# A change to a kernel

A Trainium2 kernel in raw Bass for eight cores. Each change is traced through the code before it is run; then its result is given, and at the end why.

## The inputs

From the reference program:

~~~python
kernel_name = 'mk_seq_postln_d1_jaxref_2048_d8f579'
~~~

The reference program's inputs, by name, type and shape, before any split over the cores:

~~~text
L0_attn_x: float32 [2, 4096, 2048]
L0_attn_wq_down: float32 [1536, 2048]
L0_attn_wq_up: float32 [2048, 1536]
L0_attn_wq_rope: float32 [1024, 1536]
L0_attn_q_norm_w: float32 [1536]
L0_attn_wkv_down: float32 [512, 2048]
L0_attn_kv_norm_w: float32 [512]
L0_attn_wkv_up: float32 [4096, 512]
L0_attn_wk_rope: float32 [64, 2048]
L0_attn_wo: float32 [2048, 2048]
L0_ffn_router_weight: float32 [8, 2048]
L0_ffn_sh_gate: float32 [8192, 2048]
L0_ffn_sh_up: float32 [8192, 2048]
L0_ffn_sh_down: float32 [2048, 8192]
L0_ffn_r_gate: float32 [1024, 2048]
L0_ffn_r_up: float32 [1024, 2048]
L0_ffn_r_down: float32 [2048, 1024]
~~~

## The kernel

This version passes the check below. Parts that the changes do not touch are left out, as marked.

~~~python
import numpy as np
import ml_dtypes
from contextlib import ExitStack
import concourse.bass as bass
import concourse.mybir as mybir
from concourse.bass_utils import run_bass_kernel_spmd
F32 = mybir.dt.float32
BF16 = mybir.dt.bfloat16
AX = mybir.AxisListType.X
AF = mybir.ActivationFunctionType
ALU = mybir.AluOpType
NH, DN, DR, DV = 16, 128, 64, 128
QR, KVR, D = 1536, 512, 2048
S = 4096
TOK = 1024
EPS_RMS, EPS_LN = 1e-6, 1e-5
SCALE = float(1.0 / np.sqrt(DN + DR))
PI = float(np.pi)
LN1E4 = float(np.log(10000.0))
NDC = D // 128
NRC = QR // 128
NKC = KVR // 128
NGI = 72
NGR = NGI // 8
class Sem:
    __slots__ = ("h", "n")
    def __init__(self, nc, st, name):
        self.h = st.enter_context(nc.semaphore(name))
        self.n = 0
    def inc(self, inst, k=1):
        inst.then_inc(self.h, k)
        self.n += k
    def wait(self, eng):
        if self.n:
            eng.wait_ge(self.h, self.n)
class Tokens:
    def __init__(self, nc, st):
        self.nc, self.st = nc, st
        self.held = {}
    def counter(self, name):
        return Sem(self.nc, self.st, name)
    def done(self, sem_, inst, k=1):
        sem_.inc(inst, k)
        return (sem_, sem_.n)
    def need(self, eng, *tokens):
        for tok in tokens:
            if tok is None:
                continue
            key = (id(eng), id(tok[0]))
# ... lines 50 to 86 stand in the diff
    d_wo = [tk.counter(f"d_wo{i}") for i in range(4)]
    d_tr = [tk.counter(f"d_tr{i}") for i in range(2)]
    d_gu = [tk.counter(f"d_gu{i}") for i in range(4)]
    d_wd = [tk.counter(f"d_wd{i}") for i in range(4)]
    d_rw = [tk.counter(f"d_rw{i}") for i in range(2)]
    d_out = tk.counter("d_out")
    def pe(inst):
        return done(c_pe, inst)
    def act(inst):
        return done(c_act, inst)
# ... lines 97 to 109 stand in the diff
        k = n_pd[0] % 4
        n_pd[0] += 1
        need(ten, pd_free[k])
        return k
    def row_stats(i, db, after):
        need(vec, after)
        return dve(vec.bn_stats(
            stats[:, i * 24 + db * 6:i * 24 + db * 6 + 6],
            xtile(i, db * 512, db * 512 + 512)))
# ... lines 119 to 132 left out
    wo_used = [None] * 4
# ... lines 134 to 137 left out
    def x1_tile(i, after):
        t = row_norm(i, after)
        s = i % 2
        need(vec, tr_done[s])
        t2 = dve(vec.tensor_scalar(stg[s][:], xtile(i), mv[:, 2 * i:2 * i + 1],
                                   rst[:, i:i + 1], ALU.subtract, ALU.mult))
        need(syn, t2)
        tr_done[s] = done(d_tr[s], syn.dma_start(
            x1T3[:, :, i * 128:(i + 1) * 128], stg[s][:], transpose=True), 16)
        x1T_in[i] = tr_done[s]
        need(sca, t, t2)
# ... lines 149 to 185 stand in the diff
             else wd_used[u - 4])
        wd_in[u] = done(d_wd[u % 4], gps.dma_start(wd(u), wdn[u]), 16)
    for gi in range(4):
        load_gu(gi)
# ... lines 190 to 197 stand in the diff
    def gate_up(gi, tt):
        w = n_step[0] % 2
        n_step[0] += 1
        need(ten, gu_in[gi], *x1T_in[tt * 4:tt * 4 + 4])
        wt = gu(gi)
        toks = []
        for half, (bank_, free) in enumerate(((pg[w], pg_free),
                                              (pu[w], pu_free))):
# ... lines 206 to 226 stand in the diff
        b = g % 2
        k = next_pd()
        need(ten, wd_in[g * 4 + db], h_in[(g, i // 4)])
        wt = wd(g * 4 + db)
        for ic in range(8):
            o = b * 8192 + ic * TOK + i * 128
            mm = ten.matmul(pd[k], OH[:, o:o + 128],
# ... lines 234 to 239 left out
        xd = xtile(i, db * 512, db * 512 + 512)
# ... lines 241 to 247 left out
        for db in range(4):
# ... lines 249 to 254 left out
    def load_rw(r):
        if r >= 16:
            return
        e, half = r // 2, r % 2
        need(syn, rw_used[half], tr_done[half])
        src = rw[e:e + 1, half * 1024:half * 1024 + 1024]
        rw_in[half] = done(d_rw[half], syn.dma_start(
            rwt[half], src.partition_broadcast(128)), 16)
    def logits_part(n):
        r, i = n // 8, n % 8
        e, half = r // 2, r % 2
# ... lines 266 to 272 stand in the diff
            ALU.mult, ALU.mult, accum_out=dst))
        pd_free[2 * (n % 2)] = pd_free[2 * (n % 2) + 1] = t
        rw_used[half] = t
# ... lines 276 to 310 stand in the diff
        if tt == 1 and gi + 4 < NGI:
            load_gu(gi + 4)
        if (gi, tt) == (1, 1):
            load_rw(0)
            load_rw(1)
        for _ in range(5 - tt if gi >= 2 else 0):
            if n_lg < N_LG:
                logits_part(n_lg)
                n_lg += 1
        if (gi, tt) == (15, 1):
            while n_lg < N_LG:
                logits_part(n_lg)
                n_lg += 1
            comb()
            down(0)
        if tt == 1 and gi >= 16 and gi % 8 == 0:
            down(gi // 8 - 1)
    g = NGR - 1
    for i in range(NT):
        for db in range(4):
# ... lines 331 to 333 left out
        t = act(sca.activation(xtile(i), xtile(i), AF.Identity,
                               bias=nmr[:, i:i + 1], scale=rst[:, i:i + 1]))
# ... lines 336 to 339 left out
def build_nc():
    nc = bass.Bass("TRN2", target_bir_lowering=False)
    ten, vec, sca, gps, syn = nc.tensor, nc.vector, nc.scalar, nc.gpsimd, nc.sync
    def din(name, shape):
        return nc.dram_tensor(name, shape, F32, kind="ExternalInput").ap()
# ... lines 345 to 349 left out
    qnw = din("qnw", [128, NRC])
    wkd = din("wkd", [D, KVR])
    knw = din("knw", [128, NKC])
    wku = din("wku", [KVR, NH * 256])
    wkr = din("wkr", [D, DR])
    xr = din("xr", [TOK, D])
    wo_ = din("wo", [4, 128, NH * 512])
    rw = din("rw", [8, D])
    wgu = din("wgu", [NGI, 128, 2 * NDC * 128])
    wdn = din("wdn", [NGR * 4, 128, 8 * 512])
    msk = din("msk", [128, 512])
    pos = din("pos", [1, TOK])
# ... lines 362 to 368 stand in the diff
            return Sem(nc, st, name)
        def sb(name, shape, dt):
            return st.enter_context(nc.sbuf_tensor(name, shape, dt))
        def ps(name, shape):
            return st.enter_context(nc.psum_tensor(name, shape, F32))
        ident_f = sb("ident_f", [128, 128], F32)
        iota_t = sb("iota_t", [128, 128], F32)
        ones_r = sb("ones_r", [1, 128], F32)
# ... lines 377 to 383 stand in the diff
        qnw_sb = sb("qnw_sb", [128, NRC], F32)
        knw_sb = sb("knw_sb", [128, NKC], F32)
        negpi = sb("negpi", [128, 1], F32)
        bar_s = sb("bar_s", [1, 4], F32)
        s_init = sem("s_init")
        s_hw = sem("s_hw")
        s_bar = sem("s_bar")
        s_spill = sem("s_spill")
        def barrier():
            vec.tensor_copy(bar_s[:, 0:1], bar_s[:, 1:2]).then_inc(s_bar.h, 1)
            sca.activation(bar_s[:, 2:3], bar_s[:, 1:2],
                           AF.Copy).then_inc(s_bar.h, 1)
            for e in (ten, gps, syn):
                e.nop().then_inc(s_bar.h, 1)
            s_bar.n += 5
            for e in (ten, vec, sca, gps, syn):
                e.wait_ge(s_bar.h, s_bar.n)
# ... lines 401 to 403 left out
        def psem(kind="c"):
            p = _pool[kind]
            if _pool_i[kind] >= len(p):
                p.append(Sem(nc, st, f"pool_{kind}{len(p)}"))
            s_ = p[_pool_i[kind]]
            _pool_i[kind] += 1
            return s_
        def pswd():
            return psem("sw")
# ... lines 413 to 420 stand in the diff
                            allow_small_or_imprecise_dtypes=True))
        s_init.inc(gps.memset(ones_r[:], 1.0))
        s_init.inc(gps.memset(ones_br[:], 1.0))
# ... lines 424 to 429 left out
        s_init.inc(gps.iota(ifq[:], [[0, 1]], channel_multiplier=1,
                            allow_small_or_imprecise_dtypes=True))
# ... lines 432 to 448 left out
        s_tb = sem("s_tb")
# ... lines 450 to 523 left out
        with ExitStack() as stA:
            def sbA(name, shape, dt):
                return stA.enter_context(nc.sbuf_tensor(name, shape, dt))
# ... lines 527 to 553 left out
            s_wuf = [psem() for i in range(3)]
            s_wrf = [psem() for i in range(2)]
            s_mmA = psem()
            s_evA = [psem(), psem()]
            s_sqA = [psem(), psem()]
            s_stA = psem()
            s_nrm = psem()
            s_stgn = [psem(), psem()]
            s_ppe = [psem(), psem()]
            s_rope = psem()
# ... lines 564 to 571 left out
            def load_wu(i_):
                sl = i_ % 3
                s_wuf[sl].wait(gps)
# ... lines 575 to 577 left out
            def load_wr(g4):
                sl = g4 % 2
                s_wrf[sl].wait(gps)
# ... lines 581 to 649 left out
            for h in range(NH):
                sl = h % 3
                for tt in range(2):
                    u = tt % 2
                    s_stgn[u].wait(ten)
                    s_wu[sl].wait(ten)
# ... lines 656 to 664 left out
                    eng_sem = s_wuf[sl] if tt == 1 else s_mmA
# ... lines 666 to 668 left out
                    s_stgn[u].wait(syn)
# ... lines 670 to 675 left out
            for g4 in range(4):
                sl = g4 % 2
                for half, dst in ((0, qpe_e), (1, qpe_o)):
                    u = 0
                    s_ppe[u].wait(ten)
                    s_wr[sl].wait(ten)
# ... lines 682 to 694 left out
                    eng_sem = s_wrf[sl] if half == 1 else s_mmA
# ... lines 696 to 731 left out
            for se in (s_stgn[0], s_stgn[1]):
                se.wait(syn)
            s_spq.wait(gps)
# ... lines 735 to 743 stand in the diff
            cosk_all = sbB("cosk_all", [32, S], F32)
            sink_all = sbB("sink_all", [32, S], F32)
            poskb = sbB("poskb", [1, 512], F32)
# ... lines 747 to 764 left out
            def kpos(c):
                s_tb.wait(gps)
                s_tb.inc(gps.iota(poskb[:], [[1, 512]], base=c * 512,
                                  channel_multiplier=0,
                                  allow_small_or_imprecise_dtypes=True))
# ... lines 770 to 772 left out
            s_xkf = [psem() for i in range(3)]
            s_mmB = psem()
            s_evB = [psem(), psem()]
            s_sqB = [psem(), psem()]
            s_stB = psem()
            s_nrmB = psem()
            s_krB = psem()
            s_ropeB = psem()
            s_krdma = psem()
# ... lines 782 to 788 left out
            def load_xk(kb):
                sl = kb % 3
                s_xkf[sl].wait(gps)
# ... lines 792 to 796 left out
            def emit_kv_norm(j):
                p = j % 2
                s_sqB[(NKC - 1) % 2].wait(vec)
# ... lines 800 to 833 left out
            for kb in range(8):
                sl = kb % 3
                for rc in range(NKC):
# ... lines 837 to 839 left out
                    s_xk[sl].wait(ten)
# ... lines 841 to 880 left out
                s_xkf[sl].wait(sca)
# ... lines 882 to 889 left out
                vec.wait_ge(s_tb.h, tb_done[kb])
# ... lines 891 to 906 left out
                s_ropeB.wait(syn)
# ... lines 908 to 911 left out
                                  krs[:, 512:1024])
                s_krdma.inc(i, 16)
            s_krdma.wait(syn)
# ... lines 915 to 1206 stand in the diff
    return np.concatenate([h * 64 + p for h in range(nh)])
def _qrope_perm():
    idx = []
# ... lines 1210 to 1224 left out
def _gate_up(gate, up):
    def blocks(w):
# ... lines 1227 to 1233 left out
    wgu = np.concatenate([
        _gate_up(f32("ffn_sh_gate"), f32("ffn_sh_up")),
        _gate_up(f32("ffn_r_gate"), f32("ffn_r_up"))]).reshape(NGI, 128, -1)
    wdn = np.concatenate([f32("ffn_sh_down"), f32("ffn_r_down")], axis=1)
    wdn = wdn.reshape(4, 512, NGR, 8, 128).transpose(2, 0, 4, 3, 1)
# ... lines 1239 to 1255 left out
    for core in range(8):
# ... lines 1257 to 1271 left out
    res = run_bass_kernel_spmd(nc, in_maps, core_ids=list(range(8)))
    full = np.zeros((2, S, D), dtype=np.float32)
    for core in range(8):
# ... lines 1275 to 1277 left out
~~~

## The check

Each version is built for the chip and then run in the instruction-level simulator with its race detector on. The run must end, and the outputs must be finite and agree with the reference within bounds. A version can fail by a data race, a semaphore race, a deadlock, NaN or inf, wrong values, a read of memory that it has not written, or a refusal by the build. The simulator fills memory that was never written with NaN and refuses most reads of bytes that still belong to an earlier tile. The race detector takes semaphore waits and drains, with what follows from them, as order. Queue order serves between TensorE's matmuls and transposes, except in the row-tile case below; on another engine it does not order a compute instruction's write after an earlier compute instruction's read, whatever the distance. It also counts as data races, when nothing orders them, two engines on one PSUM bank and 32-partition quadrant, reads included; two matmuls from different row tiles of one tiling mode into one bank and quadrant; and two Pool instructions in which different Q7 cores both read or both write the same 16 partitions, the cores being counted from each operand's start partition. A wait on an engine's compute instruction covers its earlier compute instructions. Most reads of SBUF or PSUM bytes last written under another tensor's name are refused, padding included.

## Change 1, to the kernel above

~~~diff
--- before.py
+++ after.py
@@ -50,37 +50,319 @@
             if self.held.get(key, 0) < tok[1]:
                 self.held[key] = tok[1]
                 eng.wait_ge(tok[0].h, tok[1])
-def emit_tail(nc, st, xr, wo_, rw, wgu, wdn, out_, osp, o_tokens):
+def emit_attn(nc, tk, at, PS, kvc, kr, qspn, qspp, wku, msk, OH):
     ten, vec, sca, gps, syn = nc.tensor, nc.vector, nc.scalar, nc.gpsimd, nc.sync
-    tk = Tokens(nc, st)
+    need, done = tk.need, tk.done
+    V2 = [at(f"V2_{i}", [128, 2 * S], BF16, 72 + 16 * i) for i in range(2)]
+    NKB = 12
+    KB = at("KB", [128, NKB * 512], BF16, 104)
+    wkg = [at(f"wkgC{i}", [128, NKC * 512], BF16, 116 + 4 * i)
+           for i in range(2)]
+    PtB = at("PtB", [128, 32 * 512], BF16, 124)
+    PtA = at("PtA", [128, 16 * 512], BF16, 156)
+    NP = 10
+    P = [at(f"P{i}", [128, 1024], BF16, 172 + 2 * i) for i in range(NP)]
+    qn = [at(f"qnC{i}", [128, TOK], BF16, 192 + 2 * i) for i in range(2)]
+    qp = [at(f"qpC{i}", [128, TOK], BF16, 196 + 2 * i) for i in range(2)]
+    idb = at("idb", [128, 128], BF16, 200)
+    mskb = at("mskb", [128, 512], BF16, 200.25)
+    nbm = at("nbm", [128, 40], F32, 201.25)
+    nm = at("nm", [128, 40], F32, 201.5)
+    ssum = at("ssum", [128, 40], F32, 201.75)
+    fs = at("fs", [128, 40], F32, 202)
+    tot = at("tot", [128, 16], F32, 202.25)
+    rt = at("rt", [128, 16], F32, 202.375)
+    jnk = at("jnk", [128, 8], F32, 202.5)
+    idi = at("idi", [128, 128], F32, 172)
+    c_pe, c_act, c_dve, c_pool = (tk.counter(f"a_{e}")
+                                  for e in ("pe", "act", "dve", "pool"))
+    d_msk = tk.counter("d_msk")
+    d_q = [tk.counter(f"d_q{i}") for i in range(2)]
+    d_wk = [tk.counter(f"d_wk{i}") for i in range(2)]
+    d_tp = [tk.counter(f"d_tp{t}") for t in range(9)]
+    def pe(inst):
+        return done(c_pe, inst)
+    def act(inst):
+        return done(c_act, inst)
+    def dve(inst):
+        return done(c_dve, inst)
+    def pool(inst):
+        return done(c_pool, inst)
+    blocks = []
+    for t in range(8, 0, -1):
+        for off in range(0, t * 512, 1024):
+            blocks.append((t, off, min(1024, t * 512 - off)))
+    NB = len(blocks)
+    cols_of = {t: [b for b in range(NB) if blocks[b][0] == t]
+               for t in range(1, 9)}
+    msk_in = done(d_msk, gps.dma_start(mskb[:], msk), 16)
+    t = pool(gps.iota(idi[:], [[1, 128]], channel_multiplier=-1,
+                      allow_small_or_imprecise_dtypes=True))
+    need(vec, t)
+    idb_in = dve(vec.tensor_scalar(idb[:], idi[:], 0.0, 1.0, ALU.is_equal,
+                                   ALU.mult))
+    need(gps, t)
+    for i in range(2):
+        pool(gps.memset(qp[i][64:128, :], 0.0))
+    zero_in = pool(gps.memset(kr[64:128, :], 0.0))
+    wku_r = wku.rearrange("(c p) o -> p c o", p=128)
+    wk_in, wk_used = {}, {}
+    q_in, s_end = {}, {}
+    k_in, v_in = {}, {}
+    s_free = [None] * 3
+    f_free = [None] * 2
+    p_free = [None] * NP
+    p_held = [0] * NP
+    to_turn = []
+    pt_in = {}
+    pv_used = {}
+    o_in = {}
+    n_blk = [0]
+    def load_wk(g):
+        need(gps, wk_used.get(g - 2))
+        wk_in[g] = done(d_wk[g % 2], gps.dma_start(
+            wkg[g % 2][:].rearrange("p (c o) -> p c o", c=NKC),
+            wku_r[:, :, g * 512:(g + 1) * 512]), 16)
+    def load_q(h):
+        u = h % 2
+        need(syn, s_end.get(h - 2))
+        done(d_q[u], syn.dma_start(qn[u][:], qspn[h]), 16)
+        q_in[h] = done(d_q[u], syn.dma_start(qp[u][0:64, :], qspp[h]), 16)
+    def fbank(f):
+        return PS[:, 3072 + f * 512:3584 + f * 512]
+    def kslot(h, blk):
+        n = (h * 8 + 7 - blk) % NKB
+        return KB[:, n * 512:(n + 1) * 512]
+    def evict(on_act, dst, src, tok):
+        if on_act:
+            need(sca, tok)
+            return act(sca.activation(dst, src, AF.Copy))
+        need(vec, tok)
+        return dve(vec.tensor_copy(dst, src))
+    def k_job(h, j, f, on_act):
+        g, hh, blk = h // 2, h % 2, 7 - j
+        need(ten, f_free[f], wk_in[g])
+        for rc in range(NKC):
+            mm = ten.matmul(
+                fbank(f), wkg[g % 2][:, rc * 512 + hh * 128:
+                                     rc * 512 + hh * 128 + 128],
+                kvc[:, rc * S + blk * 512:rc * S + blk * 512 + 512],
+                start=(rc == 0), stop=(rc == NKC - 1))
+        wk_used[g] = pe(mm)
+        f_free[f] = k_in[h] = evict(on_act, kslot(h, blk), fbank(f),
+                                    wk_used[g])
+    def v_job(g, i, f, on_act):
+        need(ten, f_free[f], wk_in[g])
+        for kc in (2 * i, 2 * i + 1):
+            for rc in range(NKC):
+                mm = ten.matmul(
+                    fbank(f)[:, (kc % 2) * 256:(kc % 2) * 256 + 256],
+                    kvc[:, rc * S + kc * 128:rc * S + kc * 128 + 128],
+                    wkg[g % 2][:, rc * 512 + 256:rc * 512 + 512],
+                    start=(rc == 0), stop=(rc == NKC - 1))
+        wk_used[g] = pe(mm)
+        f_free[f] = evict(on_act, V2[g % 2][:, i * 512:(i + 1) * 512],
+                          fbank(f), wk_used[g])
+        v_in.setdefault(g, {})[on_act] = f_free[f]
+    def pv_chunk(h, t0, c):
+        Pt = PtA if t0 == 1 else PtB
+        lo = max(t0, c + 1) - t0
+        if c == 0:
+            need(ten, f_free[0], *v_in[h // 2].values(),
+                 *(pt_in[(h, t)] for t in range(t0, t0 + 4)))
+        for kc in range(4 * c, 4 * c + 4):
+            mm = ten.matmul(
+                fbank(0)[:, lo * 128:512],
+                V2[(h // 2) % 2][:, kc * 256 + (h % 2) * 128:
+                                 kc * 256 + (h % 2) * 128 + 128],
+                Pt[:, kc * 512 + lo * 128:kc * 512 + 512],
+                start=(kc == 0), stop=(kc == 4 * t0 + 11))
+        pv_used[(h, t0, c)] = pe(mm)
+        if c == t0 + 2:
+            o = h * TOK + (t0 - 1) * 128
+            f_free[0] = o_in[(h, t0)] = evict(
+                False, OH[:, o:o + 512], fbank(0), pv_used[(h, t0, c)])
+    def col(a, h, b, e=1):
+        o = (h % 2) * NB + b
+        return a[:, o:o + e]
+    sum_in = {}
+    fs_in = {}
+    ring_of = {}
+    def s_block(h, b):
+        t, off, w = blocks[b]
+        n = n_blk[0]
+        n_blk[0] += 1
+        w3, pr = n % 3, n % NP
+        assert p_free[pr] is not p_held[pr]
+        p_held[pr] = p_free[pr]
+        ring_of[(h, b)] = pr
+        B = PS[:, w3 * 1024:w3 * 1024 + w]
+        q0 = (t - 1) * 128
+        if b == 0:
+            need(ten, q_in[h], k_in[h], idb_in, zero_in, msk_in)
+        need(ten, s_free[w3])
+        for so in range(0, w, 512):
+            ko = off + so
+            diag = ko == (t - 1) * 512
+            ten.matmul(B[:, so:so + 512], qn[h % 2][:, q0:q0 + 128],
+                       kslot(h, ko // 512), start=True, stop=False)
+            mm = ten.matmul(B[:, so:so + 512], qp[h % 2][:, q0:q0 + 128],
+                            kr[:, ko:ko + 512], start=False, stop=not diag)
+            if diag:
+                mm = ten.matmul(B[:, so:so + 512], idb[:], mskb[:],
+                                start=False, stop=True)
+        s_in = s_end[h] = pe(mm)
+        need(vec, s_in)
+        m_in = dve(vec.tensor_reduce(col(nbm, h, b), B, axis=AX, op=ALU.max,
+                                     negate=True))
+        need(vec, m_in)
+        if off == 0:
+            nm_in = dve(vec.tensor_scalar(col(nm, h, b), col(nbm, h, b),
+                                          SCALE, 0.0, ALU.mult, ALU.add))
+        else:
+            nm_in = dve(vec.tensor_scalar(
+                col(nm, h, b), col(nbm, h, b), SCALE, col(nm, h, b - 1),
+                ALU.mult, ALU.min))
+        need(sca, s_in, nm_in, p_free[pr])
+        s_free[w3] = sum_in[(h, b)] = act(sca.activation(
+            P[pr][:, 0:w], B, AF.Exp, bias=col(nm, h, b), scale=SCALE,
+            accum_out=col(ssum, h, b)))
+        bs = cols_of[t]
+        if b == bs[-1] and len(bs) > 1:
+            fs_in[(h, t)] = act(sca.activation(
+                col(fs, h, bs[0], len(bs)), col(nm, h, bs[0], len(bs)),
+                AF.Exp, bias=col(nm, h, b), scale=-1.0))
+    def finish(h, t):
+        bs = cols_of[t]
+        o = (h % 2) * 8 + t - 1
+        r = rt[:, o:o + 1]
+        if len(bs) > 1:
+            need(vec, sum_in[(h, bs[-1])], fs_in[(h, t)])
+            tt = dve(vec.scalar_tensor_tensor(
+                jnk[:, 0:len(bs)], col(fs, h, bs[0], len(bs)), 1.0,
+                col(ssum, h, bs[0], len(bs)), ALU.mult, ALU.mult,
+                accum_out=tot[:, o:o + 1]))
+            need(vec, tt)
+            r_in = dve(vec.reciprocal(r, tot[:, o:o + 1]))
+        else:
+            need(vec, sum_in[(h, bs[0])])
+            r_in = dve(vec.reciprocal(r, col(ssum, h, bs[0])))
+        for b in bs:
+            w = blocks[b][2]
+            pr = ring_of[(h, b)]
+            need(gps, r_in)
+            p_in = pool(gps.tensor_scalar(
+                P[pr][:, 0:w], P[pr][:, 0:w], r,
+                col(fs, h, b) if len(bs) > 1 else 1.0, ALU.mult, ALU.mult))
+            to_turn.append((h, b, pr, p_in))
+    def turn_blocks():
+        while to_turn:
+            h, b, pr, p_in = to_turn[0]
+            t, off, w = blocks[b]
+            t0 = 1 if t < 5 else 5
+            freed = (h - 1, t0, (off + w) // 512 - 1)
+            if h > 0 and freed not in pv_used:
+                return
+            to_turn.pop(0)
+            Pt = (PtA if t < 5 else PtB)[:].rearrange("k (c q) -> k c q",
+                                                      q=512)
+            need(syn, p_in, pv_used.get(freed))
+            pt_in[(h, t)] = done(d_tp[t], syn.dma_start(
+                Pt[:, off // 128:(off + w) // 128,
+                   (t - t0) * 128:(t - t0) * 128 + 128],
+                P[pr][:, 0:w].rearrange("q (c k) -> q c k", k=128),
+                transpose=True), 16)
+            if b == cols_of[t][-1]:
+                for i in cols_of[t]:
+                    p_free[ring_of[(h, i)]] = pt_in[(h, t)]
+    load_q(0)
+    load_q(1)
+    load_wk(0)
+    load_wk(1)
+    for j in range(8):
+        k_job(0, j, j % 2, j % 2 == 0)
+    for i in range(16):
+        v_job(0, i, i % 2, i % 2 == 0)
+    for h in range(NH):
+        jobs = []
+        last = h == NH - 1
+        if h > 0:
+            sp = 8 if last else 15
+            jobs += [(sp * c / 8, pv_chunk, (h - 1, 5, c)) for c in range(8)]
+            jobs += [(sp + 1.5 + 1.2 * c, pv_chunk, (h - 1, 1, c))
+                     for c in range(4)]
+        if not last:
+            for j, p in enumerate((3, 7, 10.5, 14, 17, 20, 24.5, 28.5)):
+                jobs.append((p, k_job, (h + 1, j, 1, True)))
+        g = h // 2 + 1
+        if g < NH // 2:
+            for i in range(8):
+                jobs.append((22 + 1.75 * i, v_job,
+                             (g, 8 * (h % 2) + i, 0 if i % 2 else 1,
+                              i % 4 == 3)))
+        jobs.sort(key=lambda x: x[0])
+        unit = 0
+        late = []
+        for b in range(NB):
+            while jobs and jobs[0][0] <= unit:
+                _, fn, a = jobs.pop(0)
+                fn(*a)
+            s_block(h, b)
+            t, off, w = blocks[b]
+            unit += w // 512
+            if late and late[0][0] <= b:
+                finish(h, late.pop(0)[1])
+            turn_blocks()
+            if b == cols_of[t][-1]:
+                late.append((b + 2, t))
+            if b == 3 and h >= 1 and h + 1 < NH:
+                load_q(h + 1)
+            if b == 8 and h % 2 == 1 and h // 2 + 2 < NH // 2:
+                load_wk(h // 2 + 2)
+        for _, fn, a in jobs:
+            fn(*a)
+        for _, t in late:
+            finish(h, t)
+        turn_blocks()
+        if h == NH - 2:
+            yield {"kv_used": wk_used[NH // 2 - 1], "s14": s_end[h],
+                   "pv13": pv_used[(h - 1, 1, 3)]}
+    for c in range(8):
+        pv_chunk(NH - 1, 5, c)
+    res = {"pvb": {c: pv_used[(NH - 1, 5, c)] for c in range(8)},
+           "ob": o_in[(NH - 1, 5)], "s15": s_end[NH - 1],
+           "s_free": s_free, "f_free": f_free}
+    yield res
+    for c in range(4):
+        pv_chunk(NH - 1, 1, c)
+    res["pva"] = pv_used[(NH - 1, 1, 3)]
+    res["oa"] = o_in[(NH - 1, 1)]
+    yield res
+def emit_tail(nc, tk, at, PS, xr, wo_, rw, wgu, wdn, out_, OH, attn):
+    ten, vec, sca, gps, syn = nc.tensor, nc.vector, nc.scalar, nc.gpsimd, nc.sync
     need, done = tk.need, tk.done
     NT = TOK // 128
-    def sb(name, shape, dt):
-        return st.enter_context(nc.sbuf_tensor(name, shape, dt))
-    xs = sb("xs", [128, NT * D], F32)
-    OH = sb("OH", [128, NH * TOK], BF16)
-    x1T = sb("x1T", [128, NDC * TOK], BF16)
-    W = sb("W", [128, 32768], BF16)
-    stg = [sb(f"stg{i}", [128, D], BF16) for i in range(2)]
-    gs = [sb(f"gs{i}", [128, 512], BF16) for i in range(2)]
-    stats = sb("stats", [128, NT * 24], F32)
-    mv = sb("mv", [128, NT * 2], F32)
-    sdv = sb("sdv", [128, NT], F32)
-    rst = sb("rst", [128, NT], F32)
-    nmr = sb("nmr", [128, NT], F32)
-    lg = sb("lg", [128, NT * 8], F32)
-    lgh = sb("lgh", [128, NT * 8], F32)
-    tmk = sb("tmk", [128, NT * 8], F32)
-    m1 = sb("m1", [128, NT], F32)
-    m2 = sb("m2", [128, NT], F32)
-    cmb = sb("cmb", [128, NT], F32)
+    xs = [at(f"xs{i}", [128, D], F32, o) for i, o in
+          enumerate((104, 144, 152, 160, 112, 120, 128, 136))]
+    x1T = at("x1T", [128, NDC * TOK], BF16, 168)
+    W0 = at("W0", [128, 16384], BF16, 0)
+    W1 = at("W1", [128, 16384], BF16, 72)
+    stg = [at(f"stg{i}", [128, D], BF16, 32 + 4 * i) for i in range(2)]
     rwt = [stg[i][:].bitcast(F32) for i in range(2)]
-    def bank(name):
-        return st.enter_context(nc.psum_tensor(name, [128, 512], F32))
-    pg = [bank(f"pg{i}") for i in range(2)]
-    pu = [bank(f"pu{i}") for i in range(2)]
-    pd4 = st.enter_context(nc.psum_tensor("pd4", [128, 2048], F32))
-    pd = [pd4[:, k * 512:(k + 1) * 512] for k in range(4)]
+    gs = [at(f"gs{i}", [128, 512], BF16, 200 + i) for i in range(2)]
+    small = at("small", [128, 448], F32, 202.75)
+    names = (("stats", 24), ("mv", 2), ("sdv", 1), ("rst", 1), ("nmr", 1),
+             ("lg", 8), ("lgh", 8), ("tmk", 8), ("m1", 1), ("m2", 1),
+             ("cmb", 1))
+    part, o = {}, 0
+    for name, k in names:
+        part[name] = small[:, o:o + k * NT]
+        o += k * NT
+    stats, mv, sdv, rst, nmr, lg, lgh, tmk, m1, m2, cmb = (
+        part[name] for name, _ in names)
+    pg = [PS[:, 2048 + k * 512:2560 + k * 512] for k in range(2)]
+    pu = [PS[:, 3072 + k * 512:3584 + k * 512] for k in range(2)]
+    pd = [PS[:, k * 512:(k + 1) * 512] for k in range(4)]
     c_pe, c_act, c_dve = (tk.counter(f"c_{e}") for e in ("pe", "act", "dve"))
     d_xs = [tk.counter(f"d_xs{i}") for i in range(NT)]
     d_o = tk.counter("d_o")
@@ -97,13 +379,7 @@
     def dve(inst):
         return done(c_dve, inst)
     def xtile(i, a=0, b=D):
-        return xs[:, i * D + a:i * D + b]
-    need(syn, *o_tokens)
-    o_in = done(d_o, syn.dma_start(OH[:], osp), 16)
-    wo_in = [done(d_wo[db], gps.dma_start(W[:, db * 8192:(db + 1) * 8192],
-                                          wo_[db]), 16) for db in range(4)]
-    xs_in = [done(d_xs[i], syn.dma_start(xtile(i), xr[i * 128:(i + 1) * 128, :]),
-                  16) for i in range(NT)]
+        return xs[i][:, a:b]
     pd_free = [None] * 4
     n_pd = [0]
     def next_pd():
@@ -149,37 +425,76 @@
         x1_in[i] = act(sca.activation(xtile(i), xtile(i), AF.Identity,
                                       bias=nmr[:, i:i + 1],
                                       scale=rst[:, i:i + 1]))
-    need(ten, o_in)
-    for db in range(4):
+    def wo_slab(db):
+        return (W0 if db < 2 else W1)[:, db % 2 * 8192:db % 2 * 8192 + 8192]
+    wo_in, xs_in = {}, {}
+    def load_wo(db, *after):
+        need(gps, *after)
+        wo_in[db] = done(d_wo[db], gps.dma_start(wo_slab(db), wo_[db]), 16)
+    def load_x(eng, i, *after):
+        need(eng, *after)
+        xs_in[i] = done(d_xs[i], eng.dma_start(
+            xtile(i), xr[i * 128:(i + 1) * 128, :]), 16)
+    def project(i, db):
         need(ten, wo_in[db])
-        for i in range(NT):
-            k = next_pd()
-            for h in range(NH):
-                mm = ten.matmul(
-                    pd[k], OH[:, h * TOK + i * 128:h * TOK + i * 128 + 128],
-                    W[:, db * 8192 + h * 512:db * 8192 + h * 512 + 512],
-                    start=(h == 0), stop=(h == NH - 1))
-            t = pe(mm)
-            need(vec, t, xs_in[i])
-            xd = xtile(i, db * 512, db * 512 + 512)
-            pd_free[k] = dve(vec.tensor_tensor(xd, xd, pd[k], ALU.add))
-            t2 = row_stats(i, db, pd_free[k])
-            if db == 3:
-                x1_tile(i, t2)
-        wo_used[db] = t
+        k = next_pd()
+        for h in range(NH):
+            mm = ten.matmul(
+                pd[k], OH[:, h * TOK + i * 128:h * TOK + i * 128 + 128],
+                wo_slab(db)[:, h * 512:h * 512 + 512],
+                start=(h == 0), stop=(h == NH - 1))
+        wo_used[db] = t = pe(mm)
+        need(vec, t, xs_in[i])
+        xd = xtile(i, db * 512, db * 512 + 512)
+        pd_free[k] = dve(vec.tensor_tensor(xd, xd, pd[k], ALU.add))
+        t = row_stats(i, db, pd_free[k])
+        if db == 3:
+            x1_tile(i, t)
+    a = next(attn)
+    load_wo(0, a["kv_used"])
+    load_wo(1)
+    load_wo(2, a["pv13"])
+    load_x(syn, 4, a["s14"])
+    a = next(attn)
+    load_x(sca, 5, a["pvb"][0])
+    load_x(sca, 6, a["pvb"][2])
+    load_x(sca, 7, a["pvb"][4])
+    load_x(syn, 0, a["s15"])
+    load_x(syn, 1, a["pvb"][6])
+    pd_free[0] = pd_free[1] = a["s_free"][0]
+    pd_free[2] = pd_free[3] = a["s_free"][1]
+    need(ten, a["ob"])
+    for i in (4, 5):
+        for db in (0, 1):
+            project(i, db)
+    a = next(attn)
+    load_wo(3, a["pva"])
+    load_x(syn, 2, a["pva"])
+    load_x(syn, 3)
+    pg_free = [a["s_free"][2]] * 2
+    pu_free = list(a["f_free"])
+    for i in (6, 7):
+        for db in (0, 1):
+            project(i, db)
+    need(ten, a["oa"])
+    for i in range(4):
+        for db in (0, 1):
+            project(i, db)
+    for db in (2, 3):
+        for i in (4, 5, 6, 7, 0, 1, 2, 3):
+            project(i, db)
     gu_in = {}
     gu_used = {}
     wd_in = {}
     wd_used = {}
     def gu(gi):
         s = gi % 4
-        return W[:, s * 4096:(s + 1) * 4096]
+        return W0[:, s * 4096:(s + 1) * 4096]
     def wd(u):
-        s = 4 + u % 4
-        return W[:, s * 4096:(s + 1) * 4096]
+        s = u % 4
+        return W1[:, s * 4096:(s + 1) * 4096]
     def load_gu(gi):
-        need(gps, wo_used[0] if gi < 2 else wo_used[1] if gi < 4
-             else gu_used[gi - 4])
+        need(gps, wo_used[1] if gi < 4 else gu_used[gi - 4])
         gu_in[gi] = done(d_gu[gi % 4], gps.dma_start(gu(gi), wgu[gi]), 16)
     def load_wd(u):
         need(gps, wo_used[2] if u < 2 else wo_used[3] if u < 4
@@ -190,8 +505,6 @@
     for u in range(4):
         load_wd(u)
     n_step = [0]
-    pg_free = [None] * 2
-    pu_free = [None] * 2
     gs_free = [None] * 2
     h_in = {}
     h_used = [None] * 2
@@ -206,21 +519,21 @@
             need(ten, free[w])
             for dc in range(NDC):
                 mm = ten.matmul(
-                    bank_[:], wt[:, half * 2048 + dc * 128:
+                    bank_, wt[:, half * 2048 + dc * 128:
                                  half * 2048 + dc * 128 + 128],
                     x1T[:, dc * TOK + tt * 512:dc * TOK + tt * 512 + 512],
                     start=(dc == 0), stop=(dc == NDC - 1))
             toks.append(pe(mm))
         gu_used[gi] = toks[1]
         need(sca, toks[0], gs_free[w])
-        pg_free[w] = act(sca.activation(gs[w][:], pg[w][:], AF.Silu))
+        pg_free[w] = act(sca.activation(gs[w][:], pg[w], AF.Silu))
         b, ic = (gi // 8) % 2, gi % 8
         if ic == 0:
             need(vec, h_used[b])
         need(vec, toks[1], pg_free[w])
         o = b * 8192 + ic * TOK + tt * 512
         pu_free[w] = dve(vec.tensor_tensor(OH[:, o:o + 512], gs[w][:],
-                                           pu[w][:], ALU.mult))
+                                           pu[w], ALU.mult))
         gs_free[w] = pu_free[w]
         h_in[(gi // 8, tt)] = pu_free[w]
     def down_block(g, i, db):
@@ -266,7 +579,7 @@
         q = i * 8 + e
         need(vec, rw_in[half], x1_in[i])
         dst = (lgh if half == 0 else lg)[:, q:q + 1]
-        jk = pd4[:, (n % 2) * 1024:(n % 2) * 1024 + 1024]
+        jk = PS[:, (n % 2) * 1024:(n % 2) * 1024 + 1024]
         need(vec, pd_free[2 * (n % 2)], pd_free[2 * (n % 2) + 1])
         t = dve(vec.scalar_tensor_tensor(
             jk, xtile(i, half * 1024, half * 1024 + 1024), 1.0, rwt[half],
@@ -276,35 +589,35 @@
         if i == 7:
             load_rw(r + 2)
     def comb():
-        l3 = lg[:].rearrange("p (i e) -> p i e", e=8)
-        t3 = tmk[:].rearrange("p (i e) -> p i e", e=8)
+        l3 = lg.rearrange("p (i e) -> p i e", e=8)
+        t3 = tmk.rearrange("p (i e) -> p i e", e=8)
         need(vec, *rw_used)
-        t = dve(vec.tensor_tensor(lg[:], lg[:], lgh[:], ALU.add))
+        t = dve(vec.tensor_tensor(lg, lg, lgh, ALU.add))
         need(vec, t)
-        t = dve(vec.reduce_max(m1[:], l3, axis=AX))
+        t = dve(vec.reduce_max(m1, l3, axis=AX))
         need(vec, t)
-        t = dve(vec.tensor_tensor(t3, l3, m1[:].unsqueeze(2).to_broadcast(
+        t = dve(vec.tensor_tensor(t3, l3, m1.unsqueeze(2).to_broadcast(
             [128, NT, 8]), ALU.subtract))
         need(vec, t)
-        t = dve(vec.tensor_scalar(lgh[:], tmk[:], 0.0, -1e30, ALU.is_ge,
+        t = dve(vec.tensor_scalar(lgh, tmk, 0.0, -1e30, ALU.is_ge,
                                   ALU.mult))
         need(vec, t)
-        t = dve(vec.tensor_tensor(tmk[:], tmk[:], lgh[:], ALU.add))
+        t = dve(vec.tensor_tensor(tmk, tmk, lgh, ALU.add))
         need(vec, t)
-        t = dve(vec.reduce_max(m2[:], t3, axis=AX))
+        t = dve(vec.reduce_max(m2, t3, axis=AX))
         need(sca, t)
-        t = act(sca.activation(m2[:], m2[:], AF.Exp))
+        t = act(sca.activation(m2, m2, AF.Exp))
         need(vec, t)
-        t = dve(vec.tensor_scalar(m1[:], m2[:], 1.0, 0.0, ALU.add, ALU.add))
+        t = dve(vec.tensor_scalar(m1, m2, 1.0, 0.0, ALU.add, ALU.add))
         need(vec, t)
-        t = dve(vec.reciprocal(m1[:], m1[:]))
+        t = dve(vec.reciprocal(m1, m1))
         need(vec, t)
-        t = dve(vec.tensor_tensor(m2[:], m2[:], m1[:], ALU.mult))
+        t = dve(vec.tensor_tensor(m2, m2, m1, ALU.mult))
         need(vec, t)
-        cmb_in = dve(vec.tensor_tensor(cmb[:], m1[:], m2[:], ALU.add))
+        cmb_in = dve(vec.tensor_tensor(cmb, m1, m2, ALU.add))
         need(vec, cmb_in)
-    steps = [(0, 0), (1, 0), (0, 1), (1, 1)]
-    steps += [(gi, tt) for gi in range(2, NGI) for tt in range(2)]
+    steps = [(0, 1), (1, 1), (0, 0), (1, 0)]
+    steps += [(gi, tt) for gi in range(2, NGI) for tt in (1, 0)]
     n_lg = 0
     for gi, tt in steps:
         gate_up(gi, tt)
@@ -362,7 +675,6 @@
     out_ = nc.dram_tensor("out", [TOK, D], F32, kind="ExternalOutput").ap()
     qspn = nc.dram_tensor("qspn", [NH, 128, TOK], BF16, kind="Internal").ap()
     qspp = nc.dram_tensor("qspp", [NH, DR, TOK], BF16, kind="Internal").ap()
-    osp = nc.dram_tensor("osp", [128, NH * TOK], BF16, kind="Internal").ap()
     st = ExitStack()
     with st:
         def sem(name):
@@ -377,7 +689,6 @@
         ones_br = sb("ones_br", [1, 128], BF16)
         ones_c = sb("ones_c", [128, 1], F32)
         ones_cb = sb("ones_cb", [128, 1], BF16)
-        masksb = sb("masksb", [128, 512], F32)
         ifq = sb("ifq", [32, 1], F32)
         ifa = sb("ifa", [32, 1], F32)
         ifb = sb("ifb", [32, 1], F32)
@@ -413,8 +724,7 @@
         def pool_reset():
             _pool_i["c"] = 0
             _pool_i["sw"] = 0
-        for dst, src in ((masksb, msk), (qnw_sb, qnw),
-                         (knw_sb, knw)):
+        for dst, src in ((qnw_sb, qnw), (knw_sb, knw)):
             i = syn.dma_start(dst[:], src)
             s_hw.inc(i, 16)
         s_init.inc(gps.iota(iota_t[:], [[1, 128]], channel_multiplier=-1,
@@ -735,9 +1045,14 @@
             s_spill.wait(gps)
             barrier()
         stQ.close()
-        stBC = ExitStack()
-        kvc_bf = stBC.enter_context(nc.sbuf_tensor("kvc_bf", [128, NKC * S], BF16))
-        kr_bf = stBC.enter_context(nc.sbuf_tensor("kr_bf", [DR, S], BF16))
+        base0 = -(-nc.sbuf_base // 32) * 32
+        def at(name, shape, dt, kb):
+            return nc.alloc_sbuf_tensor_at(name, shape, dt,
+                                           offset=base0 + int(kb * 1024))
+        stBC = st
+        sb("kv_place", [128, 20 * 1024 + 32], BF16)
+        kvc_bf = at("kvc_bf", [128, NKC * S], BF16, 0)
+        kr_bf = at("kr_bf", [128, S], BF16, 32)
         with ExitStack() as stB:
             def sbB(name, shape, dt):
                 return stB.enter_context(nc.sbuf_tensor(name, shape, dt))
@@ -915,292 +1230,12 @@
             barrier()
         pool_reset()
         stT.close()
-        PTS = [0] * 10
-        for t in range(1, 10):
-            PTS[t] = PTS[t - 1] + 4 * (t - 1) * 128
-        NPT = PTS[9]
-        def tpp_val(gslot):
-            return 16 * (gslot // 3 + 1)
-        with ExitStack() as stC:
-            def sbC(name, shape, dt):
-                return stC.enter_context(nc.sbuf_tensor(name, shape, dt))
-            K2 = sbC("K2", [128, 2 * S], BF16)
-            V2 = [sbC(f"V2_{i}", [128, 2 * S], BF16) for i in range(2)]
-            wkg = [sbC(f"wkgC{i}", [128, NKC * 512], BF16) for i in range(2)]
-            S2 = [sbC("S2_0", [128, S], F32),
-                  sbC("S2_1", [128, 7 * 512], F32)]
-            P2 = [sbC(f"P2_{i}", [128, S], BF16) for i in range(3)]
-            ostg = [sbC(f"ostg{i}", [128, TOK], BF16) for i in range(2)]
-            Pt = sbC("Pt", [128, NPT], BF16)
-            qn_sl = [sbC(f"qnC{i}", [128, TOK], BF16) for i in range(2)]
-            qp_sl = [sbC(f"qpC{i}", [DR, TOK], BF16) for i in range(2)]
-            smx = sbC("smx", [128, 8], F32)
-            sclC = sbC("sclC", [128, 1], F32)
-            nsclC = sbC("nsclC", [128, 1], F32)
-            smn = sbC("smn", [128, 8], F32)
-            ssum = sbC("ssum", [128, 8], F32)
-            srcp = sbC("srcp", [128, 8], F32)
-            psC = lambda n: stC.enter_context(
-                nc.psum_tensor(n, [128, 1024], F32))
-            pa = [psC("paC0"), psC("paC1"), psC("paC2")]
-            pO = psC("pOC")
-            s_qn = [pswd(), pswd()]
-            s_qp = [pswd(), pswd()]
-            s_wkg = [pswd(), pswd()]
-            s_osp = [pswd(), pswd()]
-            s_tpp = [sem(f"s_tp{i}") for i in range(3)]
-            s_qfree = psem()
-            s_wkfree = psem()
-            s_mmC = psem()
-            s_paC = [psem(), psem(), psem()]
-            s_smax = psem()
-            s_sexp = psem()
-            s_sscl = psem()
-            s_pvq = psem()
-            s_oev = psem()
-            PVQ0 = s_pvq.n
-            wku_r = wku.rearrange("(c p) o -> p c o", p=128)
-            def load_wkg(g):
-                sl = g % 2
-                s_wkfree.wait(gps)
-                s_wkg[sl].inc(
-                    gps.dma_start(wkg[sl][:].rearrange("p (c o) -> p c o",
-                                                       c=NKC),
-                                  wku_r[:, :, g * 512:(g + 1) * 512]), 16)
-            def load_q(h):
-                u = h % 2
-                s_qfree.wait(gps)
-                s_qn[u].inc(gps.dma_start(qn_sl[u][:], qspn[h]), 16)
-                s_qp[u].inc(gps.dma_start(qp_sl[u][:], qspp[h]), 16)
-            _rot = [0]
-            def fill_bank():
-                w = _rot[0] % 3
-                _rot[0] += 1
-                return w
-            def emit_kbuild(g):
-                sl = g % 2
-                s_mmC.wait(ten)
-                s_qfree.wait(ten)
-                for hh in range(2):
-                    for tq in range(4):
-                        w = fill_bank()
-                        s_paC[w].wait(ten)
-                        if hh == 0 and tq == 0:
-                            s_wkg[sl].wait(ten)
-                        for rc in range(NKC):
-                            for bk in range(2):
-                                i = ten.matmul(
-                                    pa[w][:, bk * 512:bk * 512 + 512],
-                                    wkg[sl][:, rc * 512 + hh * 128:
-                                            rc * 512 + hh * 128 + 128],
-                                    kvc_bf[:, rc * S + tq * 1024 + bk * 512:
-                                           rc * S + tq * 1024 + bk * 512 + 512],
-                                    start=(rc == 0), stop=(rc == NKC - 1))
-                        s_mmC.inc(i)
-                        s_mmC.wait(sca)
-                        i = sca.activation(
-                            K2[:, hh * S + tq * 1024:
-                               hh * S + tq * 1024 + 1024],
-                            pa[w][:], AF.Copy)
-                        s_paC[w].inc(i)
-            def emit_vbuild(g):
-                sl = g % 2
-                vb = g % 2
-                if g >= 2:
-                    ten.wait_ge(s_pvq.h, PVQ0 + 8 * (2 * (g - 2) + 2))
-                for f in range(8):
-                    w = fill_bank()
-                    s_paC[w].wait(ten)
-                    if f == 0:
-                        s_wkg[sl].wait(ten)
-                    for kc in range(f * 4, f * 4 + 4):
-                        for rc in range(NKC):
-                            i = ten.matmul(
-                                pa[w][:, (kc % 4) * 256:(kc % 4) * 256 + 256],
-                                kvc_bf[:, rc * S + kc * 128:
-                                       rc * S + kc * 128 + 128],
-                                wkg[sl][:, rc * 512 + 256: rc * 512 + 512],
-                                start=(rc == 0), stop=(rc == NKC - 1))
-                    cov = s_wkfree if f == 7 else s_mmC
-                    cov.inc(i)
-                    cov.wait(vec)
-                    i = vec.tensor_copy(V2[vb][:, f * 1024:(f + 1) * 1024],
-                                        pa[w][:])
-                    s_paC[w].inc(i)
-            def emit_s(h, slots, stt):
-                u = h % 2
-                hh = h % 2
-                smax_at, exp_at, scl_at, u2_of = stt
-                def emit_exp(t):
-                    c = t - 1
-                    gs = 8 * h + (8 - t)
-                    u2 = gs % 3
-                    u2_of[t] = u2
-                    sca.wait_ge(s_smax.h, smax_at[t])
-                    if gs >= 3:
-                        sca.wait_ge(s_tpp[gs % 3].h, tpp_val(gs - 3))
-                    i = sca.activation(P2[u2][:, 0:t * 512],
-                                       S2[t % 2][:, 0:t * 512], AF.Exp,
-                                       bias=smn[:, c:c + 1], scale=sclC[:],
-                                       accum_out=ssum[:, c:c + 1])
-                    s_sexp.inc(i)
-                    exp_at[t] = s_sexp.n
-                def emit_scale(t):
-                    c = t - 1
-                    vec.wait_ge(s_sexp.h, exp_at[t])
-                    s_sscl.inc(vec.reciprocal(srcp[:, c:c + 1],
-                                              ssum[:, c:c + 1]))
-                    s_sscl.wait(vec)
-                    s_sscl.inc(vec.tensor_scalar(
-                        P2[u2_of[t]][:, 0:t * 512], P2[u2_of[t]][:, 0:t * 512],
-                        srcp[:, c:c + 1], 0.0, ALU.mult, ALU.add))
-                    scl_at[t] = s_sscl.n
-                if slots[0] == 8:
-                    s_paC[0].wait(ten)
-                    s_paC[1].wait(ten)
-                    s_qn[u].wait(ten)
-                    s_qp[u].wait(ten)
-                    s_sexp.wait(sca)
-                    s_smax.wait(vec)
-                    s_sscl.wait(sca)
-                for t in slots:
-                    qc0 = (t - 1) * 128
-                    nun = (t + 1) // 2
-                    SP = S2[t % 2]
-                    for uu in range(nun):
-                        width = min(1024, t * 512 - uu * 1024)
-                        w = fill_bank()
-                        s_paC[w].wait(ten)
-                        for bk in range(width // 512):
-                            o = uu * 1024 + bk * 512
-                            ten.matmul(pa[w][:, bk * 512:bk * 512 + 512],
-                                       qn_sl[u][:, qc0:qc0 + 128],
-                                       K2[:, hh * S + o: hh * S + o + 512],
-                                       start=True, stop=False)
-                            i = ten.matmul(pa[w][:, bk * 512:bk * 512 + 512],
-                                           qp_sl[u][:, qc0:qc0 + 128],
-                                           kr_bf[:, o: o + 512],
-                                           start=False, stop=True)
-                        last = (t == 1)
-                        cov = s_qfree if last else s_mmC
-                        cov.inc(i)
-                        base = uu * 1024
-                        moff = width - 512 if uu == nun - 1 else width
-                        if moff > 0:
-                            cov.wait(sca)
-                            if t <= 6:
-                                sca.wait_ge(s_sexp.h, exp_at[t + 2])
-                            i2 = sca.activation(SP[:, base:base + moff],
-                                                pa[w][:, 0:moff], AF.Copy)
-                            s_paC[w].inc(i2)
-                        if uu == nun - 1:
-                            cov.wait(vec)
-                            if t <= 6:
-                                vec.wait_ge(s_sexp.h, exp_at[t + 2])
-                            i2 = vec.tensor_tensor(
-                                SP[:, base + moff:base + width],
-                                pa[w][:, moff:width], masksb[:], ALU.add)
-                            s_paC[w].inc(i2)
-                    c = t - 1
-                    s_paC[0].wait(vec)
-                    s_paC[1].wait(vec)
-                    s_paC[2].wait(vec)
-                    s_smax.inc(vec.reduce_max(smx[:, c:c + 1],
-                                              SP[:, 0:t * 512], axis=AX))
-                    s_smax.wait(vec)
-                    s_smax.inc(vec.tensor_tensor(
-                        smn[:, c:c + 1], smx[:, c:c + 1], nsclC[:],
-                        ALU.mult))
-                    smax_at[t] = s_smax.n
-                    if t + 1 <= 8 and (t + 1) in smax_at:
-                        emit_exp(t + 1)
-                    if t + 2 <= 8 and (t + 2) in exp_at:
-                        emit_scale(t + 2)
-                if slots[-1] == 1:
-                    emit_exp(1)
-                    emit_scale(2)
-                    emit_scale(1)
-            def emit_softmax(h, scl_at, u2_of):
-                for t in range(8, 0, -1):
-                    gs = 8 * h + (8 - t)
-                    syn.wait_ge(s_sscl.h, scl_at[t])
-                    if h >= 1:
-                        syn.wait_ge(s_pvq.h, PVQ0 + 8 * (h - 1) + t)
-                    nb = 4 * t
-                    dst = Pt[:, PTS[t]:PTS[t] + nb * 128].rearrange(
-                        "k (b q) -> k b q", b=nb)
-                    src_ = P2[u2_of[t]][:, 0:nb * 128].rearrange(
-                        "q (b k) -> q b k", b=nb)
-                    s_tpp[gs % 3].inc(
-                        syn.dma_start(dst, src_, transpose=True), 16)
-            def emit_pv(h):
-                hh = h % 2
-                vb = (h // 2) % 2
-                s_paC[0].wait(ten)
-                s_paC[1].wait(ten)
-                s_paC[2].wait(ten)
-                s_oev.wait(ten)
-                gl = 8 * h + 7
-                for p in range(3):
-                    ten.wait_ge(s_tpp[p].h, tpp_val(gl - ((gl - p) % 3)))
-                for kc in range(32):
-                    tmin = kc // 4 + 1
-                    for t in range(tmin, 9):
-                        i = ten.matmul(
-                            pO[:, (t - 1) * 128: t * 128],
-                            V2[vb][:, kc * 256 + hh * 128:
-                                   kc * 256 + hh * 128 + 128],
-                            Pt[:, PTS[t] + kc * 128: PTS[t] + kc * 128 + 128],
-                            start=(kc == 0 and t in (1, 5)),
-                            stop=(kc == 15 and t == 4) or (kc == 31 and t == 8))
-                    if kc % 4 == 3:
-                        s_pvq.inc(i)
-                vec.wait_ge(s_pvq.h, PVQ0 + 8 * (h + 1))
-                if h >= 2:
-                    vec.wait_ge(s_osp[h % 2].h, s_osp[h % 2].n)
-                s_oev.inc(vec.tensor_copy(ostg[h % 2][:], pO[:]))
-                s_oev.wait(gps)
-                s_osp[h % 2].inc(
-                    gps.dma_start(osp[:, h * TOK:(h + 1) * TOK],
-                                  ostg[h % 2][:]), 16)
-            s_scl = psem()
-            s_scl.inc(gps.memset(sclC[:], float(DN + DR)))
-            s_scl.wait(sca)
-            s_scl.inc(sca.activation(sclC[:], sclC[:], AF.Sqrt))
-            s_scl.wait(vec)
-            s_scl.inc(vec.reciprocal(sclC[:], sclC[:]))
-            s_scl.wait(vec)
-            s_scl.inc(vec.tensor_scalar(nsclC[:], sclC[:], -1.0, 0.0,
-                                        ALU.mult, ALU.add))
-            s_scl.wait(vec)
-            s_scl.wait(sca)
-            load_wkg(0)
-            load_q(0)
-            load_wkg(1)
-            load_q(1)
-            emit_kbuild(0)
-            emit_vbuild(0)
-            for h in range(NH):
-                g = h // 2
-                if h % 2 == 0 and g + 2 <= 7:
-                    load_wkg(g + 2)
-                stt = ({}, {}, {}, {})
-                emit_s(h, [8, 7], stt)
-                if h >= 1:
-                    emit_pv(h - 1)
-                emit_s(h, [6, 5, 4, 3, 2, 1], stt)
-                emit_softmax(h, stt[2], stt[3])
-                if h % 2 == 1 and g + 1 <= 7:
-                    emit_kbuild(g + 1)
-                    emit_vbuild(g + 1)
-                if h + 2 < NH:
-                    load_q(h + 2)
-            emit_pv(NH - 1)
-            barrier()
-        pool_reset()
-        stBC.close()
-        emit_tail(nc, st, xr, wo_, rw, wgu, wdn, out_, osp,
-                  [(s_osp[0], s_osp[0].n), (s_osp[1], s_osp[1].n)])
+        PS = st.enter_context(nc.psum_tensor("PS", [128, 4096], F32))
+        OH = at("OH", [128, NH * TOK], BF16, 40)
+        tk = Tokens(nc, st)
+        attn = emit_attn(nc, tk, at, PS, kvc_bf, kr_bf, qspn, qspp, wku, msk,
+                         OH)
+        emit_tail(nc, tk, at, PS, xr, wo_, rw, wgu, wdn, out_, OH, attn)
     return nc
 def _deint(nh):
     p = np.concatenate([np.arange(0, 64, 2), np.arange(1, 64, 2)])
~~~

### Trace

1. Hunks in order.
- `emit_attn` is new: SBUF tensors placed by `at`, PSUM `PS` in 1024-column windows (banks 0-5) plus `fbank` (6, 7), ring `P` of 10, `KB` of 12 slots, `PtA`/`PtB`, counters `a_*`, `d_q`, `d_wk`, `d_tp`.
- `emit_tail`: `xs` in eight pieces, `W` split into `W0`/`W1`, small tensors packed into `small`, `pg`/`pu`/`pd` as slices of `PS`.
- Projection: `project`, `load_wo`, `load_x`, interleaved with `next(attn)`.
- `load_gu` now waits on `wo_used[1]` for gi < 4; `pg_free`/`pu_free` start from attention tokens.
- `comb` drops `[:]`; `steps` changes its tt order.
- `build_nc`: `osp` and `masksb` removed; `kv_place`, `kvc_bf`, `kr_bf` [128, S], `PS` and `OH` added; old attention removed.

2. Space. The highest tensor is `small`: 202.75 KiB + 1792 B = 209408 B above `base0`. The printed persistent tensors are three of 512 B, one of 256 B, and ten small ones taking 320 B once padded (`ones_c`, `ones_cb`, `ifq`, `ifa`, `ifb`, `negpi`, `bar_s`, `knw_sb` at 32 each, `qnw_sb` at 64). That corrects to nine small ones, still 320 B. The total is 2112 + 209408 = 211520, under about 208 KiB. Whether `stT` lies below `base0` is in lines left out. No overflow is shown.

3. Does the `P` ring's assert fire? Block b uses slot b % 10, as each head has 20 blocks. t=8 (b 0-3) is finished at b=5. For h ≥ 1 its last block needs pv chunk (h-1,5,7) at position 13.125 (7 for the last head), emitted before b=7 (unit 14), so `p_free` changes by b=7, before b=10. t=7 is finished at b=9 and its slots are next used from b=14. t=6 is finished at b=12, next used at b=18. t=2 and t=1 are finished at the head's end. The assert holds.

4. `KB`: `k_job(h+1, j)` writes slot (8h+8+j) % 12. For j=4..7 this replaces head h's blk 7, 6, 5, 4. Their last readers end at units 8, 15, 21, 26, and the jobs sit at 17, 20, 24.5, 28.5. The eviction waits on `wk_used[g]`, a later TensorE token. Head 0 evicts on two engines while `k_in[0]` names only VectorE's; `v_job(0,0,...)` makes TensorE wait on `f_free[0]`, ScalarE's j=6. Closed.

5. `V2` and bank 6. `v_job` starts at position 22 and the last pv chunk is at 20.1, so neither the open accumulation in `fbank(0)` nor the older group's `V2` is overwritten. The pv group starts over all 512 columns at kc=0 and narrows by `lo`. Each `Pt` region is rewritten only after `pv_used.get(freed)`, whose c is the last chunk covering it.

6. Score windows: TensorE waits on `s_free[w3]`; ScalarE waits on `s_in, nm_in`, so it reads after VectorE's reduction of the same banks. Successive windows are disjoint banks. Closed by `need(sca, s_in, nm_in, p_free[pr])`.

7. Pool: `iota` starts at partition 0 and the memsets at 64, so different Q7 cores serve 64-79. `need(gps, t)` separates them. The later `gps.tensor_scalar` follows `r_in`, which follows scores that waited on `zero_in`. `idi` shares bytes with `P0`; TensorE waited on `idb_in` before the first exp. `qp` and `kr` rows 64-127 are zeroed under their own names.

8. Shared DMA counters: `q_in[h]` is the sum after both loads, and the next pair waits on `s_end` two heads back. `d_tp[t]` is waited only at its last block's total, and the next head's increments follow pv chunks that waited for that total. No partial wait arises.

9. Handover to the tail. `W0` (0-32) replaces `kvc` after `wk_used[7]`. `W1` low (72-88) is `V2_0`, last read by head 13, `pv13`. `xs4` (112-120) covers KB slots 8-11 and `wkg0`; head 15 uses slots 0-7, so `s14` suffices. `xs5`, `xs6`, `xs7`, `xs1` cover PtB chunks 0, 1-2, 3-4, 5-6 with `pvb` 0, 2, 4, 6. `xs2`, `xs3` and `W1` high wait on `pva`. `pd_free` takes windows 0 and 1, `pg_free` window 2, `pu_free` the f banks. `stg` over `kr` is written after later TensorE tokens. All closed.

10. `load_gu` for gi < 4 waits on `wo_used[1]`, the final project(3,1), which follows project(3,0) on TensorE. Slabs 0 and 1 are thus free. `load_wd` with `wo_used[2]`/`[3]` matches the halves of `W1`.

11. Gate/up steps. The list is now `steps = [(0, 1), (1, 1), (0, 0), (1, 0)]`, then `for tt in (1, 0)`. The following lines are unchanged: `if tt == 1 and gi + 4 < NGI: load_gu(gi + 4)`. Does tt == 1 still mark the last use of slot gi % 4? First trip, (0,1): `gate_up` reads `gu(0)` = `W0[:, 0:4096]` and sets `gu_used[0] = toks[1]`. Then `load_gu(4)` runs `need(gps, ... gu_used[gi - 4])`, meaning gu_used[0] from this first pass only, and issues a DMA into `gu(4)`, slot 0, the same 8 KiB per partition. Second trip: `load_gu(5)` does the same to slot 1. Third trip, (0,0): `gate_up(0, 0)` executes `need(ten, gu_in[0], ...)`, a token already met, and reads `gu(0)` with 32 matmuls.

12. Could anything order those matmuls against the DMA? The gps queue waits on a TensorE count reached before (0,0) starts. `gu_in[0]` has count 16 on `d_gu[0]`, while the DMA raises it to 32, and TensorE does not wait for 32 before (4,1). The other waits of (0,0) are on `x1T_in`, `pg_free` and `pu_free`, none tied to this DMA. The write and the reads of `W0[:, 0:4096]` are unordered. Middle trip gi=30: after (30,1), `load_gu(34)` overwrites slot 2 while (30,0) still has to read it. The last such load is at gi=67. In the old list tt=1 came second for every gi, so the same condition was correct there.

13. Rest of the loop: `down(0)` at (15,1) reads hidden group 0, complete after gi=7. `down(1)` at (16,1) follows (15,0), so `h_in[(1,0)]` exists. `load_rw` at (1,1) has its own waits. These hold.

14. Ranking: the attention and the handover closed everywhere the lines are printed. The one fault is step 11, weight slots refilled between the two token halves. It recurs for gi = 0..67 on every schedule, since no wait covers the second half's reads. Wrong weights would follow too, but the detector meets the unordered DMA write and TensorE read first. The forecast is a data race on `W0`.

Verdict before the run: it fails with a data race (chance of passing: 3 in 100).

### Result

The version failed with a data race.

~~~text
RaceCondition: Single-core race (core 0)
READ(W0_3669) without proper synchronization with prior op WRITE(W0_3669) that updates d_gu0 to 32, but this READ only waited on d_gu0 >= 16. The prior op is SDMA packets on SWDGE queue 0 (qPoolDynamic) engines 0,1,2,3,4,5,6,7,8,9,10,11,12,13,14,15 (#89 on engine 0).
Prior Instruction I-13533 :  PL DMACopy out=[dt.bfloat16@W0_3669_set:[[16384, 128], [1, 4096]]] in=[dt.float32@wgu_set+2097152:[[4096, 128], [1, 4096]]] queue=qPoolDynamic mode=Copy oob_is_err=True cce_op=AluOpType.bypass single_packet=False ant_dge_precooked=False  update:S[d_gu0]+=16
Current Instruction I-13583 :  PE Matmult out=[dt.float32@PS_set+2048:[[4096, 128], [1, 512]]] in=[dt.bfloat16@x1T_3668_set:[[16384, 128], [1, 512]], dt.bfloat16@W0_3669_set:[[16384, 128], [1, 128]]] start_tensor_calc=True stop_tensor_calc=False tile_size=(128, 128) tile_position=(0, 0) 
~~~

## Trying a fix

Step 11 found it. The write is `load_gu(4)`, whose 16 raises `d_gu0` to 32; the matmul I-13583, in `gate_up(0, 0)`, waited only for count 16, from `load_gu(0)`. The refill has to follow the second half, now `tt == 0`.

~~~diff
--- before.py
+++ after.py
@@ -622,5 +622,5 @@
     for gi, tt in steps:
         gate_up(gi, tt)
-        if tt == 1 and gi + 4 < NGI:
+        if tt == 0 and gi + 4 < NGI:
             load_gu(gi + 4)
         if (gi, tt) == (1, 1):
~~~

With the test on `tt == 0`, `gu_used[gi]` is the token of the second pass when `load_gu(gi + 4)` waits on it, so both passes' reads precede the refill. Each load is still emitted before `(gi + 4, 1)`, so no wait cycle appears. At (15,1) `down(0)` now comes before `load_gu(19)`, which adds no backward wait. No space or count changes. The left-out lines of `down` and the run past the old stop remain the risk. Chance of passing: 90 in 100.

The patched version passed the check.

The pass confirms that refilling on `tt == 0` ends the race and that moving `down(0)` ahead of `load_gu(19)` brings no deadlock; the patched version was not run on a chip. The patch cures the fault. It keeps the new attention, the handover and the reversed halves, and gives up only the too-early refills, which were never safe. The printed code shows no other line to mend.

## Why change 1 failed

The deciding rule comes from the code and the message: a weight slot may be refilled only after the last reader of its old contents, so what the refill waits on must cover that reader: its own token or one that follows it. Before the change tt = 1 ran second for every gi, so `gu_used[gi]` already named the second pass when the load was issued. A chip could be harmed too: the Trainium skill's page "Trainium Architecture — The Big Picture" says that the engines run in parallel and synchronize only through semaphores, and `load_gu(4)` waited for no token of the second pass, so `gate_up(0, 0)` could multiply by the weights of gi = 4.

The trace in hindsight. Step 11 decided it, and step 12 closed the way out by showing that TensorE never waits for the refill's count before its second pass. Recounted, the P-ring releases, the KB positions, the 211520 B total, the 32 matmuls and the last load at gi = 67 agree with the code. Step 2 leaned on left-out lines for `stT`. The pass of the patched version, which keeps the attention and the handover, supports steps 2 to 10 in the simulator only. The trace named no second fault, and none showed.

To carry over. When a change alters the order of passes over a shared slot, check every condition such as `tt == 1` that stands for "last use", above all the one that issues the refill DMA and the token it waits on.
